# A change to a kernel

A Trainium2 kernel in raw Bass. Each change is traced through the code before it is run; then its result is given, and at the end why.

## The inputs

From the reference program:

~~~python
kernel_name = 'mk_adaln_d1_jaxref_r8_327db2'
_drawn_inputs = setup_inputs
def setup_inputs(seed: int=0):
    np.random.seed(seed)
    _w = jnp.asarray
    def _L0_attn_setup():
        import jax, jax.numpy as jnp
        import numpy as np
        N_HEADS = 16
        PALACE_PERIOD = 8
        def _palace_mask(T, inter_palace_weight):
            idx = jnp.arange(T) % PALACE_PERIOD
            intra = idx[:, None] == idx[None, :]
            w = jax.nn.sigmoid(inter_palace_weight)
            return jnp.where(intra, jnp.float32(1.0), w)
        key = jax.random.key(seed)
        B, T, D = (2, 256, 128)
        x = jax.random.normal(key, (B, T, D), dtype=jnp.float32)
        inter_palace_weight = jnp.array(0.1, dtype=jnp.float32)
        return {'x': x, 'inter_palace_weight': inter_palace_weight}
    _L0_attn_in = _L0_attn_setup()
    def _L0_ffn_setup():
        import jax, jax.numpy as jnp
        import numpy as np
        B, L, D = (2, 256, 128)
        E = 15
        H = D * 1
        K = 3
        T = 1.0
        key = jax.random.key(seed)
        ks = jax.random.split(key, 12)
        s = 0.02
        return {'x': jax.random.normal(ks[0], (B, L, D), dtype=jnp.float32), 'router_W': jax.random.normal(ks[1], (D, E), dtype=jnp.float32) * s, 'router_b': jnp.zeros((E,), dtype=jnp.float32), 'sW1': jax.random.normal(ks[2], (D, H), dtype=jnp.float32) * s, 'sb1': jnp.zeros((H,), dtype=jnp.float32), 'sW2': jax.random.normal(ks[3], (H, D), dtype=jnp.float32) * s, 'sb2': jnp.zeros((D,), dtype=jnp.float32), 'eW1': jax.random.normal(ks[4], (E, D, H), dtype=jnp.float32) * s, 'eb1': jnp.zeros((E, H), dtype=jnp.float32), 'eW2': jax.random.normal(ks[5], (E, H, D), dtype=jnp.float32) * s, 'eb2': jnp.zeros((E, D), dtype=jnp.float32)}
    _L0_ffn_in = _L0_ffn_setup()
    _L0_c = _w((lambda *s: np.random.randn(*s).astype(np.float32) * 0.05)(2, 128))
    _L0_wmod = _w((lambda *s: np.random.randn(*s).astype(np.float32) * 0.05)(128, 6 * 128) * 128 ** (-0.5))
    _d = {'L0_attn_x': _L0_attn_in['x'], 'L0_attn_inter_palace_weight': _L0_attn_in['inter_palace_weight'], 'L0_ffn_router_W': _L0_ffn_in['router_W'], 'L0_ffn_router_b': _L0_ffn_in['router_b'], 'L0_ffn_sW1': _L0_ffn_in['sW1'], 'L0_ffn_sb1': _L0_ffn_in['sb1'], 'L0_ffn_sW2': _L0_ffn_in['sW2'], 'L0_ffn_sb2': _L0_ffn_in['sb2'], 'L0_ffn_eW1': _L0_ffn_in['eW1'], 'L0_ffn_eb1': _L0_ffn_in['eb1'], 'L0_ffn_eW2': _L0_ffn_in['eW2'], 'L0_ffn_eb2': _L0_ffn_in['eb2'], 'L0_c': _L0_c, 'L0_wmod': _L0_wmod}
    _x0 = _d['L0_attn_x']
    _d['L0_attn_x'] = jax.random.normal(jax.random.fold_in(jax.random.key(seed), 1), (2, 1024, 128), dtype=_x0.dtype)
    del _x0
    return _d
def setup_inputs(seed=0):
    import zlib
    import numpy as np
    out = dict(_drawn_inputs(seed))
    spreads = {'L0_ffn_router_b': (0.0, 0.8),
     'L0_ffn_sb1': (0.0, 0.8),
     'L0_ffn_sb2': (0.0, 0.287),
     'L0_ffn_eb1': (0.0, 0.8),
     'L0_ffn_eb2': (0.0, 0.8)}
    factors = {'L0_ffn_router_W': 8.0,
     'L0_ffn_sW1': 7.359,
     'L0_ffn_sW2': 5.814,
     'L0_ffn_eW1': 8.0,
     'L0_ffn_eW2': 8.0}
    for name, (base, spread) in spreads.items():
        noise = np.random.default_rng([zlib.crc32(name.encode()), seed]).standard_normal(out[name].shape)
        drawn = base * np.exp(spread * noise) if base else spread * noise
        out[name] = jnp.asarray(drawn.astype(out[name].dtype))
    for name, factor in factors.items():
        out[name] = (out[name] * factor).astype(out[name].dtype)
    return out
~~~

## The kernel

This version passes the check below. Parts that the changes do not touch are left out, as marked.

~~~python
from contextlib import ExitStack
import concourse.bass as bass
from concourse import mybir
F32 = mybir.dt.float32
BF16 = mybir.dt.bfloat16
I32 = mybir.dt.int32
U32 = mybir.dt.uint32
ALU = mybir.AluOpType
ACT = mybir.ActivationFunctionType
AX = mybir.AxisListType
RMAX = bass.bass_isa.ReduceOp.max
B, T, D = 2, 1024, 128
H, HD = 16, 8
C = 8
M = T // C
E, K = 15, 3
NT = B * T
TILES = B * C
HG = B * H
G = 4
EPS = 1e-5
SCALE = HD ** -0.5
SAFE_EXPONENT = 60.0
ROUNDING = 1.001
# ... lines 25 to 31 stand in the diff
BODY = 2 * SEC
OUT_AT = 6
H2T_AT, LOGIT_AT, CWT_AT = 12, 20, SEC + 18
SLOTS = 3
CH = 512
HALVES = T // CH
FCH = T // CH
# ... lines 39 to 41 left out
def adaln_block(nc, x, ipw, router_w, router_b, sw1, sb1, sw2, sb2, ew1, eb1, ew2, eb2, cvec, wmod, out,
                force_exact=False):
    ctx = ExitStack()
    with ctx:
        def sb(name, shape, dt=F32):
            return ctx.enter_context(nc.sbuf_tensor(name, shape, dt))
        def ps(name, shape):
            return ctx.enter_context(nc.psum_tensor(name, shape, F32))
        def sem(name):
            return ctx.enter_context(nc.semaphore(name))
        x_sb = sb("x_sb", [128, C, B * D])
        h_sb = sb("h_sb", [128, C, B * D])
        attn = sb("attn", [128, C, B * D])
        hT = sb("hT", [128, NT])
        hw = sb("hw", [128, T])
        rem = sb("rem", [128, 2, T])
        part = sb("part", [128, B, PARTS, 2, T], BF16)
        keys = [sb(f"keys{j}", [KROWS, G, T], BF16) for j in range(2)]
        qry = [sb(f"qry{j}", [KROWS, G, 2, T], BF16) for j in range(2)]
        val = [sb(f"val{j}", [128, C, G, 32]) for j in range(2)]
        prob = [sb(f"prob{j}", [128, G, T]) for j in range(2)]
        oT = sb("oT", [128, T])
        rden = sb("rden", [128, C, G])
# ... lines 65 to 67 left out
        cT = sb("cT", [128, B])
        sil = sb("sil", [128, 4, B])
        silb = sb("silb", [128, B, 128])
        wm = sb("wm", [128, 6 * D])
# ... lines 72 to 77 stand in the diff
        rstd = sb("rstd", [128, B, 3, C])
        rint = sb("rint", [128, B, 2, C], I32)
        reach = sb("reach", [128, 8])
        flag = sb("flag", [128, 1], I32)
        shift = sb("shift", [128, HG, C])
        srem = sb("srem", [128, B * 128])
        spart1 = sb("spart1", [128, PARTS], BF16)
        spart = sb("spart", [128, PARTS, B * 128], BF16)
# ... lines 86 to 89 left out
        b2r = sb("b2r", [E, D])
        w1 = [sb(f"w1_{k}", [128, D]) for k in range(3)]
        w2 = [sb(f"w2_{k}", [128, D]) for k in range(3)]
# ... lines 93 to 98 left out
        ws1 = sb("ws1", [128, D])
        ws2 = sb("ws2", [128, D])
        bs1 = sb("bs1", [128, 1])
        free = part[:].rearrange("p b a s t -> p (b a s t)").bitcast(F32)
        cwb = [free[:, k * T:(k + 1) * T] for k in range(3)]
        cwr = [free[0:1, (3 + k) * T:(4 + k) * T] for k in range(3)]
        cwT = rem[0:E]
        hid = prob[0][:].rearrange("p q (a t) -> p (q a) t", t=CH)
        gat = prob[1][:].rearrange("p q (a t) -> p (q a) t", t=CH)
# ... lines 108 to 136 stand in the diff
        opnd = [sem("opnd0"), sem("opnd1")]
        val_ok = [sem("val_ok0"), sem("val_ok1")]
        filled = sem("filled")
# ... lines 140 to 159 left out
        ffn_mm = sem("ffn_mm")
        ffT_ok = sem("ffT_ok")
        y_mm = sem("y_mm")
# ... lines 163 to 169 stand in the diff
            extra = {H2T_AT: "h2T", LOGIT_AT: "logit", CWT_AT: "cwT"} if last else {}
            told = []
            for j in range(2):
                section = [("score", j, u // G, u % G) for u in range(G * C)]
                section.insert(OUT_AT, ("none" if first and j == 0 else "turn", j, 0, 0))
                told += section
            for at in sorted(extra):
                told.insert(at, (extra[at], 0, 0, 0))
            return told
        FIRST, MIDDLE, LAST = uses(first=True), uses(), uses(last=True)
        def fill_count(it, r, body):
            return BODY * it - (0 if body is FIRST else 1) + sum(u[0] != "none" for u in body[:r + 1])
        def exp_count(it, units):
            return G * STEPS * it + units
        def pv_count(it, step, half):
            return HALVES * STEPS * it - HALVES + HALVES * step + half + 1
        def evac_count(it, j, half):
            return 2 * HALVES * it - HALVES + HALVES * j + half + 1
        def norm_count(it, j):
            return 2 * it + j
        def chunk(b, m, q):
            return FALL * b + FCH * m + q
# ... lines 192 to 197 stand in the diff
            if hi - lo > 1:
                with eng.Fori(lo, hi) as i:
                    for k in range(3):
                        work(i, k)
            else:
                for k in range(3):
                    work(lo, k)
# ... lines 205 to 214 stand in the diff
                sp.dma_start(b2c[:, 0:1], sb2.rearrange("(h o) -> h o", o=1)).then_inc(ld_ffn, 16)
                sp.dma_start(b2r[:], eb2).then_inc(ld_ffn, 16)
                sp.dma_start(ws1[:], sw1).then_inc(ld_ffn, 16)
                sp.dma_start(ws2[:], sw2).then_inc(ld_ffn, 16)
                sp.dma_start(bs1[:], sb1.rearrange("(h o) -> h o", o=1)).then_inc(ld_ffn, 16)
# ... lines 220 to 275 stand in the diff
                    load_group(it, j)
            def load_row(b, e, k):
                sp.dma_start(cwr[k], cw_d[b, bass.ds(e, 1), :]).then_inc(row_ld[k], 16)
# ... lines 279 to 282 left out
            for b in range(B):
# ... lines 284 to 294 left out
                with sp.Fori(1, E // 3) as i:
# ... lines 296 to 301 left out
            for b in range(B):
                sp.wait_ge(y_ok, b + 1)
                sp.dma_start(out_v[b], h_sb[:, :, cols(b)]).then_inc(out_wr, 16)
            sp.wait_ge(out_wr, 16 * B)
        @block.gpsimd
        def _(pool):
# ... lines 308 to 318 left out
            for j in range(2):
                last = nc.gpsimd.memset(val[j][:, :, :, HD:HD + 1], 1.0)
            last.then_inc(consts, 1)
            for j in range(2):
                last = nc.gpsimd.memset(keys[j][:], 1.0)
            last.then_inc(consts, 1)
# ... lines 325 to 341 stand in the diff
                    copy_values(it, j)
            def spread(b, i, k):
                pool.wait_ge(row_ld[k], 16 * (E // 3 * b + i + 1))
                pool.wait_ge(pool_seq, 3 + E * b + 3 * i + k)
                nc.gpsimd.tensor_tensor(spare[:], ones[0:1, 0:1], ones[0:1, 0:1], ALU.mult).then_inc(pool_seq, 1)
                nc.gpsimd.partition_broadcast(cwb[k], cwr[k], 128).then_inc(cwb_ok, 1)
# ... lines 348 to 350 left out
            def weight(i, k):
                spread(0, i, k)
                for q in range(FCH):
# ... lines 354 to 357 left out
                    nc.gpsimd.tensor_tensor(gat[:, 2 * k + q], hid[:, 2 * k + q], cwb[k][:, q * CH:(q + 1) * CH],
                                            ALU.mult).then_inc(gat_ok, 1)
            experts(pool, 0, 0, E // 3, weight)
            def spread1(i, k):
                pool.wait_ge(gat_ok, RING + chunk(1, 3 * i + k - 1, 0))
                spread(1, i, k)
# ... lines 364 to 391 stand in the diff
                act.wait_ge(lsub, b + 1)
                nc.scalar.activation(lg[:, b, 1], lg[:, b, 0], ACT.Exp).then_inc(lexp, 1)
            def weights_to_sbuf(b, src):
                nc.scalar.activation(cwT[:, b], src[0:E, :], ACT.Copy).then_inc(cwT_ok, 1)
            def exps(it, body):
                for r, (kind, j, c, q) in enumerate(body):
                    if kind in ("none", "turn", "logit"):
                        continue
                    act.wait_ge(filled, fill_count(it, r, body))
                    if kind == "h2T":
                        h2_to_sbuf(0, slot[r % SLOTS])
                    elif kind == "cwT":
                        weights_to_sbuf(0, slot[r % SLOTS])
                    else:
                        step = C * j + c
                        if q == 0 and not (body is FIRST and step < 2):
                            act.wait_ge(pv_done, pv_count(it, step - 1, HALVES - 1))
                        nc.scalar.activation(prob[c % 2][:, q, :], slot[r % SLOTS][:], ACT.Exp,
                                             scale=SCALE).then_inc(exp_done, 1)
# ... lines 411 to 413 left out
            with act.Fori(1, ITERS - 1) as it:
                exps(it, MIDDLE)
            exps(ITERS - 1, LAST)
            def hidden(b, m, at, bias, after=None):
                for q in range(FCH):
# ... lines 419 to 421 left out
                    nc.scalar.activation(hid[:, at + q], up_bank[(at + q) % UPB], ACT.Relu,
                                         bias=bias).then_inc(hid_ok, 1)
# ... lines 424 to 448 left out
        def _(dve):
            seq = [0]
            v = nc.vector
            def link(ins):
                seq[0] += 1
                ins.then_inc(dve_seq, 1)
                dve.wait_ge(dve_seq, seq[0])
            dve.wait_ge(act_exp, 2)
            link(v.tensor_scalar(sil[:, 1], sil[:, 0], 1.0, None, ALU.add))
            link(v.reciprocal(sil[:, 2], sil[:, 1]))
            link(v.tensor_tensor(sil[:, 3], sil[:, 2], cT[:], ALU.mult))
            dve.wait_ge(consts, 2)
            for b in range(B):
                v.tensor_scalar(silb[:, b], ones[:], sil[:, 3, b:b + 1], None, ALU.mult).then_inc(silu_ok, 1)
            link(v.tensor_scalar(wcol[:, 1:2], wcol[:, 1:2], 1.0, None, ALU.add))
            v.reciprocal(wcol[:, 2:3], wcol[:, 1:2]).then_inc(silu_ok, 1)
            def statistics(src, b):
                for c in range(C):
                    last = v.bn_stats(stats[:, c], src[:, c, cols(b)])
                link(last)
                for c in range(C):
                    last = v.bn_aggr(mv[:, b, c], stats[:, c])
                link(last)
                var, y, t = rstd[:, b, 0], rstd[:, b, 1], rstd[:, b, 2]
                link(v.tensor_scalar(var, mv[:, b, :, 1], EPS, None, ALU.add))
                link(v.tensor_scalar(rint[:, b, 0], var.bitcast(I32), 1, None, ALU.logical_shift_right))
                link(v.tensor_scalar(rint[:, b, 1], rint[:, b, 0], -1.0, float(0x5F3759DF), ALU.mult, ALU.add))
                link(v.tensor_copy(y, rint[:, b, 1].bitcast(F32)))
                for _ in range(3):
# ... lines 478 to 502 stand in the diff
                link(v.tensor_scalar(dst, dst, 0.0, 2.0, ALU.is_ge, ALU.mult))
                link(v.scalar_tensor_tensor(dst, dst, -1.0, tmp, ALU.add, ALU.mult))
            def cut(b):
                for half in range(HALVES):
                    at = slice(half * CH, (half + 1) * CH)
                    src = hT[:, b * T + half * CH:b * T + (half + 1) * CH]
# ... lines 509 to 532 stand in the diff
            limit = 1.0 if force_exact else -SAFE_EXPONENT / SCALE
            v.tensor_scalar(flag[:], reach[:, 4:5], limit, None, ALU.is_lt).then_inc(flag_ok, 1)
# ... lines 535 to 557 stand in the diff
                v.tensor_copy(spart[:, 0], sT).then_inc(ex_seq, 1)
                dve.wait_ge(ex_seq, 1)
                v.tensor_tensor(srem[:], sT, spart[:, 0], ALU.subtract).then_inc(ex_seq, 1)
                dve.wait_ge(ex_seq, 2)
# ... lines 562 to 568 stand in the diff
            link(v.tensor_copy(gbT[:, 2], gbT[:, 0]))
            link(v.tensor_scalar(gbT[:, 3], gbT[:, 0], b2c[:, 0:1], None, ALU.mult))
            def take_sums(it, j):
                for half in range(HALVES):
                    dve.wait_ge(pv_done, pv_count(it, C * j, half))
                    v.tensor_copy(oT[:, half * CH:(half + 1) * CH],
                                  acc[:, half * CH:(half + 1) * CH]).then_inc(evac, 1)
            def divide(it, j, count, src):
                dve.wait_ge(filled, count)
                sums = src[:].rearrange("m (c q k) -> m c q k", c=C, q=G)
                link(v.reciprocal(rden[:], sums[:, :, :, HD]))
                at = G * HD * (2 * it + j - 1)
                v.tensor_tensor(attn[:, :, at:at + G * HD].rearrange("m c (q d) -> m c q d", q=G),
                                sums[:, :, :, 0:HD], rden[:].unsqueeze(3).broadcast_to((128, C, G, HD)),
                                ALU.mult).then_inc(norm_done, 1)
            def residual(b):
                a = attn[:, :, cols(b)]
                link(v.tensor_tensor(a, a, over_classes(mod[:, 2, cols(b)]), ALU.mult))
                link(v.tensor_tensor(a, a, x_sb[:, :, cols(b)], ALU.add))
            def route(b, src):
                def over_tiles(row):
                    return row.unsqueeze(1).broadcast_to((128, C, E))
                def over_experts(col):
                    return col.unsqueeze(2).broadcast_to((128, C, E))
# ... lines 593 to 596 left out
                v.tensor_tensor(l0, l0, over_experts(lred[:, b, 0]), ALU.subtract).then_inc(lsub, 1)
                dve.wait_ge(lexp, b + 1)
                link(v.tensor_reduce(lred[:, b, 1], l1, AX.X, ALU.add))
                link(v.reciprocal(lred[:, b, 2], lred[:, b, 1]))
                link(v.tensor_tensor(l0, l1, over_experts(lred[:, b, 2]), ALU.mult))
                for c in range(C):
                    last = v.max(top[:, b, c], l0[:, c])
                link(last)
                for c in range(C):
                    last = v.max_index(topi[:, b, c], top[:, b, c], l0[:, c])
                link(last)
                link(v.tensor_copy(topf[:, b], topi[:, b]))
                link(v.tensor_tensor(l1, over_tiles(iota[:]), over_experts(topf[:, b, :, 0]), ALU.is_equal))
                for k in range(1, K):
                    link(v.tensor_tensor(l2, over_tiles(iota[:]), over_experts(topf[:, b, :, k]), ALU.is_equal))
                    link(v.tensor_tensor(l1, l1, l2, ALU.add))
                v.tensor_tensor(l3, l0, l1, ALU.mult).then_inc(cw_ok, 1)
            for it in range(ITERS):
                body = FIRST if it == 0 else LAST if it == ITERS - 1 else MIDDLE
                for j in range(2):
# ... lines 617 to 619 left out
                    r = body.index(("turn", j, 0, 0))
                    divide(it, j, fill_count(it, r, body), slot[r % SLOTS])
                    if (it, j) == (ITERS // 2, 0):
# ... lines 623 to 629 stand in the diff
                        route(0, slot[r % SLOTS])
            take_sums(ITERS, 0)
            divide(ITERS, 0, fill_count(ITERS - 1, len(LAST), LAST) + 1, slot[2])
# ... lines 633 to 639 stand in the diff
                dve.wait_ge(hid_ok, UPB + chunk(1, 0, q) + 1)
                dve.wait_ge(l2_done, RING + FALL)
                v.tensor_copy(gat[:, q + 4], hid[:, q + 4]).then_inc(gat_ok, 1)
            def weight(i, k):
                dve.wait_ge(cwb_ok, E + 3 * i + k + 1)
                for q in range(FCH):
# ... lines 646 to 648 left out
                    v.tensor_tensor(gat[:, 2 * k + q], hid[:, 2 * k + q], cwb[k][:, q * CH:(q + 1) * CH],
                                    ALU.mult).then_inc(gat_ok, 1)
            experts(dve, 1, 0, E // 3, weight)
            for b in range(B):
                dve.wait_ge(y_mm, b + 1)
                v.tensor_tensor(h_sb[:, :, cols(b)], attn[:, :, cols(b)],
                                slot[b][:].rearrange("m (c d) -> m c d", c=C), ALU.add).then_inc(y_ok, 1)
        @block.tensor
        def _(pe):
            mm = nc.tensor.matmul
            def turn(dst, src, lo=0, hi=C):
                for c in range(lo, hi):
# ... lines 661 to 672 stand in the diff
                for half in range(HALVES):
                    turn(slot[b], lambda c: h_sb[:, c, cols(b)], half * C // HALVES,
                         (half + 1) * C // HALVES).then_inc(hT_mm, 1)
            def scores(dst, j, q, c, rows):
                k_c = keys[j][0:rows, q, c * M:(c + 1) * M]
                for half in range(HALVES):
                    lo, hi = half * CH, (half + 1) * CH
                    cuts = [(lo, hi, 1)]
                    if lo <= c * M < hi:
                        cuts = [(lo, c * M, 1), (c * M, (c + 1) * M, 0), ((c + 1) * M, hi, 1)]
                    for a, z, s in cuts:
                        if z > a:
                            last = mm(dst[:, a:z], k_c, qry[j][0:rows, q, s, a:z], start=True, stop=True)
# ... lines 686 to 699 stand in the diff
                last.then_inc(shiftT_mm, 1)
                pe.wait_ge(spart_ok, 2)
            def weigh(jv, cp, half):
                for q in range(G):
                    last = mm(acc[32 * q:32 * q + 32, half * CH:(half + 1) * CH], val[jv][:, cp, q, :],
                              prob[cp % 2][:, q, half * CH:(half + 1) * CH], start=cp == 0, stop=cp == C - 1,
                              tile_position=(0, 32 * q))
                last.then_inc(pv_done, 1)
            def logits(b, dst):
                for c in range(C):
                    last = mm(dst[:, 16 * c:16 * c + E], hT[:, b * T + c * M:b * T + (c + 1) * M], rw[:],
                              start=True, stop=True)
                return last
            def turn_weights(b, dst):
                return turn(dst[0:E], lambda c: lg[:, b, 3, c])
            def free_slot(it, r, body):
# ... lines 716 to 722 left out
                kind, j = body[p][0:2]
                if kind == "turn":
# ... lines 725 to 733 left out
            def attend(it, body):
                for r, (kind, j, c, q) in enumerate(body):
                    if kind == "none":
                        continue
                    dst = slot[r % SLOTS]
                    free_slot(it, r, body)
                    if kind == "turn":
                        pe.wait_ge(evac, evac_count(it, j, HALVES - 1))
                        turn(dst, lambda c: oT[:, c * M:(c + 1) * M]).then_inc(filled, 1)
                    elif kind == "h2T":
                        pe.wait_ge(h_ok, 3)
                        turn(dst, lambda c: h_sb[:, c, cols(0)]).then_inc(filled, 1)
                    elif kind == "logit":
                        pe.wait_ge(h2T_ok, 1)
                        pe.wait_ge(ld_ffn, 112)
                        logits(0, dst).then_inc(filled, 1)
                    elif kind == "cwT":
                        pe.wait_ge(cw_ok, 1)
                        turn_weights(0, dst).then_inc(filled, 1)
                    if kind != "score":
                        continue
                    if c == 0 and q == 0:
                        pe.wait_ge(opnd[j], 16 * (KEY_LOADS + QUERY_LOADS + SHIFT_LOADS) * (it + 1))
                    scores(dst, j, q, c, KROWS).then_inc(filled, 1)
                    step = C * j + c
                    if q % 2 == 1 and not (body is FIRST and step == 0):
                        half, cp, jp = q // 2, (c - 1) % C, j if c else 1 - j
                        if half == 0:
                            pe.wait_ge(exp_done, exp_count(it, G * step))
                            if cp == 0:
                                pe.wait_ge(val_ok[jp], it + 1)
# ... lines 765 to 772 stand in the diff
            attend(ITERS - 1, LAST)
            pe.wait_ge(exp_done, exp_count(ITERS, 0))
            for half in range(HALVES):
                weigh(1, C - 1, half)
            def up(b, m, at, w, fresh=False):
                for q in range(FCH):
                    n = chunk(b, m, q)
                    pe.wait_ge(hid_ok, UPB + n - q if fresh else n + 1)
                    mm(up_bank[(at + q) % UPB], w[:], hT[:, b * T + q * CH:b * T + (q + 1) * CH],
                       start=True, stop=True).then_inc(l1_done, 1)
            def down(b, m, at, w, start=False):
                for q in range(FCH):
                    pe.wait_ge(gat_ok, RING + chunk(b, m, q) + 1)
                    mm(acc[:, q * CH:(q + 1) * CH], w[:], gat[:, at + q], start=start, stop=False).then_inc(l2_done, 1)
            def loaded(b, i, k):
                pe.wait_ge(w_ld[k], 48 * (E // 3 * b + i + 1))
            def routed(b, i, k, last=False):
                if not last:
# ... lines 791 to 794 left out
            def close(b):
                for q in range(FCH):
                    last = mm(acc[:, q * CH:(q + 1) * CH], b2r[:], cwT[:, b, q * CH:(q + 1) * CH], start=False, stop=True)
                last.then_inc(ffn_mm, 1)
# ... lines 799 to 801 left out
            pe.wait_ge(evac, evac_count(ITERS, 0, HALVES - 1))
            turn(slot[2], lambda c: oT[:, c * M:(c + 1) * M]).then_inc(filled, 1)
# ... lines 804 to 807 left out
            pe.wait_ge(h_ok, 4)
            turn(slot[2], lambda c: h_sb[:, c, cols(1)]).then_inc(h2T_mm, 1)
            experts(pe, 0, 2, 3, lambda i, k: routed(0, i, k))
            pe.wait_ge(h2T_ok, 2)
            logits(1, slot[2]).then_inc(logit_mm, 1)
            experts(pe, 0, 3, 4, lambda i, k: routed(0, i, k))
            pe.wait_ge(cw_ok, 2)
            turn_weights(1, slot[2]).then_inc(cwT_mm, 1)
# ... lines 816 to 827 left out
            for b in range(B):
                pe.wait_ge(ffT_ok, FCH * (b + 1))
                turn(slot[b], lambda c: hT[:, b * T + c * M:b * T + (c + 1) * M]).then_inc(y_mm, 1)
# ... lines 831 to 849 left out
~~~

## The check

Each version is built for the chip and then run in the instruction-level simulator with its race detector on. The run must end, and the outputs must be finite and agree with the reference within bounds. A version can fail by a data race, a semaphore race, a deadlock, NaN or inf, wrong values, a read of memory that it has not written, or a refusal by the build. The simulator fills memory that was never written with NaN and refuses most reads of bytes that still belong to an earlier tile. The race detector takes semaphore waits and drains, with what follows from them, as order. Queue order serves between TensorE's matmuls and transposes, except in the row-tile case below; on another engine it does not order a compute instruction's write after an earlier compute instruction's read, whatever the distance. It also counts as data races, when nothing orders them, two engines on one PSUM bank and 32-partition quadrant, reads included; two matmuls from different row tiles of one tiling mode into one bank and quadrant; and two Pool instructions in which different Q7 cores both read or both write the same 16 partitions, the cores being counted from each operand's start partition. A wait on an engine's compute instruction covers its earlier compute instructions. Most reads of SBUF or PSUM bytes last written under another tensor's name are refused, padding included.

## Change 1, to the kernel above

~~~diff
--- before.py
+++ after.py
@@ -25,7 +25,8 @@
 PARTS = 3
 ROWS = PARTS * PARTS * HD
 KROWS = ROWS + PARTS
-KEY_LOADS, QUERY_LOADS, SHIFT_LOADS = PARTS * PARTS, PARTS, 2
+NG = HG // G
+KEY_LOADS, QUERY_LOADS, SHIFT_LOADS = PARTS, 1, 2
 STEPS = 2 * C
 ITERS = HG // G // 2
 SEC = G * C + 1
@@ -72,6 +73,9 @@
         mod = sb("mod", [128, 5, B * D])
         modt = sb("modt", [128, B * D])
         gbT = sb("gbT", [128, 4, B])
+        modT = sb("modT", [128, 3, B])
+        aff = sb("aff", [128, 3, B])
+        wmp = sb("wmp", [128, 2 * D])
         wcol = sb("wcol", [128, 3])
         stats = sb("stats", [128, C, 6])
         mv = sb("mv", [128, B, C, 2])
@@ -108,29 +112,37 @@
         slot = [ps(f"slot{k}", [128, T]) for k in range(SLOTS)]
         acc = ps("acc", [128, T])
         up_bank = [slot[0][:, 0:CH], slot[0][:, CH:T], slot[1][:, 0:CH]]
-        part_d = nc.dram_tensor("part_d", (HG, PARTS, HD, 2, T), BF16, kind="Internal").ap()
+        key_d = nc.dram_tensor("key_d", (NG, PARTS, HD, G, T), BF16, kind="Internal").ap()
+        qry_d = nc.dram_tensor("qry_d", (NG, PARTS, HD, G, 2, T), BF16, kind="Internal").ap()
         shift_d = nc.dram_tensor("shift_d", (PARTS, HG, T), BF16, kind="Internal").ap()
         cw_d = nc.dram_tensor("cw_d", (B, E, T), F32, kind="Internal").ap()
-        ld_mod = sem("ld_mod")
+        ld_c = sem("ld_c")
+        ld_wm = sem("ld_wm")
         ld_x = [sem("ld_x0"), sem("ld_x1")]
         ld_ffn = sem("ld_ffn")
         consts = sem("consts")
         act_exp = sem("act_exp")
         silu_ok = sem("silu_ok")
+        wmp_ok = sem("wmp_ok")
         mod_mm = sem("mod_mm")
+        mod_ok = sem("mod_ok")
+        ca1_ok = sem("ca1_ok")
+        aff_ok = sem("aff_ok")
+        reach_ok = sem("reach_ok")
         h_ok = sem("h_ok")
+        hmod_ok = sem("hmod_ok")
         hT_mm = sem("hT_mm")
         hT_ok = sem("hT_ok")
+        hw_ok = sem("hw_ok")
         rem_ok = sem("rem_ok")
         cut_a = sem("cut_a")
         cut_v = sem("cut_v")
-        part_wr = [sem("part_wr0"), sem("part_wr1")]
+        part_wr = [sem(f"part_wr{k}") for k in range(3)]
         flag_ok = sem("flag_ok")
         ex_ld = sem("ex_ld")
         ex_mm = sem("ex_mm")
         ex_max = sem("ex_max")
         ex_seq = sem("ex_seq")
-        mod_used = sem("mod_used")
         shiftT_mm = sem("shiftT_mm")
         spart_ok = sem("spart_ok")
         shift_wr = sem("shift_wr")
@@ -163,7 +175,6 @@
         y_ok = sem("y_ok")
         out_wr = sem("out_wr")
         dve_seq = sem("dve_seq")
-        act_seq = sem("act_seq")
         pool_seq = sem("pool_seq")
         block = ctx.enter_context(nc.Block())
         def uses(last=False, first=False):
@@ -192,6 +203,22 @@
         def exact_wanted(eng):
             eng.wait_ge(flag_ok, 1)
             return eng.value_load(flag[0:1, 0:1], min_val=0, max_val=1)
+        PART_WRITES = [2 * PARTS, 2 * PARTS, 2 * PARTS]
+        def write_part(eng, b, p, lo, hi, signal):
+            eng.wait_ge(cut_v, 8 * b + (5, 6, 8)[p])
+            if b == 0:
+                eng.wait_ge(cut_a, (3, 4, 4)[p])
+            src = part[32 * lo:32 * hi, b, p]
+            lo, hi = NG // B * b + lo, NG // B * b + hi
+            eng.dma_start(key_d[lo:hi, p].rearrange("n d q t -> n (d q) t"), src[:, 0]).then_inc(signal, 16)
+            eng.dma_start(qry_d[lo:hi, p].rearrange("n d q s t -> n (d q) (s t)"),
+                          src.rearrange("f s t -> f (s t)")).then_inc(signal, 16)
+        def in_groups(row):
+            return row.rearrange("p (n q d) -> p n d q", q=G, d=HD)
+        def grouped(row):
+            return row.rearrange("p (n d q) -> p n d q", q=G, d=HD)
+        def over_classes(row):
+            return row.unsqueeze(1).broadcast_to((128, C, D))
         def cols(b):
             return slice(b * D, (b + 1) * D)
         def experts(eng, b, lo, hi, work):
@@ -205,10 +232,10 @@
         @block.sync
         def _(sp):
             with nc.allow_non_contiguous_dma(reason="small transposed vectors"):
-                sp.dma_start(cT[:], cvec.rearrange("b d -> d b")).then_inc(ld_mod, 16)
-                sp.dma_start(wcol[:, 0:1], ipw.partition_broadcast(128)).then_inc(ld_mod, 16)
+                sp.dma_start(cT[:], cvec.rearrange("b d -> d b")).then_inc(ld_c, 16)
                 sp.dma_start(x_sb[:, :, cols(0)], x[0].rearrange("(m c) d -> m c d", c=C)).then_inc(ld_x[0], 16)
-                sp.dma_start(wm[:], wmod).then_inc(ld_mod, 16)
+                sp.dma_start(wcol[:, 0:1], ipw.partition_broadcast(128)).then_inc(ld_c, 16)
+                sp.dma_start(wm[:], wmod).then_inc(ld_wm, 16)
                 sp.dma_start(x_sb[:, :, cols(1)], x[1].rearrange("(m c) d -> m c d", c=C)).then_inc(ld_x[1], 16)
                 sp.dma_start(rw[:], router_w).then_inc(ld_ffn, 16)
                 sp.dma_start(rb[:], router_b.partition_broadcast(128)).then_inc(ld_ffn, 16)
@@ -220,56 +247,50 @@
             def write_shift():
                 sp.dma_start(shift_d.rearrange("p (b h) (c m) -> p b (h c) m", b=B, c=C).rearrange("p b q m -> q p b m"),
                              spart[:].rearrange("q p (b m) -> q p b m", b=B)).then_inc(shift_wr, 16)
-            def write_parts(b):
-                for p in range(PARTS):
-                    sp.wait_ge(cut_v, 8 * b + (5, 6, 8)[p])
-                    sp.wait_ge(cut_a, 4 * b + (3, 4, 4)[p])
-                    sp.dma_start(part_d[b * H:(b + 1) * H, p],
-                                 part[:, b, p].rearrange("f s t -> f (s t)")).then_inc(part_wr[b], 16)
-            def load_keys(dst, g, n, signal):
+            def load_keys(dst, n, signal):
                 for a in range(PARTS):
-                    for r in range(PARTS):
-                        at = HD * (PARTS * a + r)
-                        sp.dma_start(dst[at:at + HD, 0:n], part_d[bass.ds(g, n), a, :, 0].rearrange("g d t -> d g t")
-                                     ).then_inc(signal, 16)
-            def load_queries(dst, g, n, signal):
-                src = part_d[bass.ds(g, n)].rearrange("g p d s t -> (p d) g (s t)")
-                for r in range(PARTS):
-                    at = PARTS * HD * r
-                    sp.dma_start(dst[at:at + PARTS * HD, 0:n].rearrange("k g s t -> k g (s t)"), src
-                                 ).then_inc(signal, 16)
+                    at = HD * PARTS * a
+                    src = key_d[bass.ds(n, 1), a].rearrange("n d q t -> n d (q t)")
+                    sp.dma_start(dst[at:at + PARTS * HD].rearrange("k q t -> k (q t)"),
+                                 src.broadcast_to((PARTS, HD, G * T))).then_inc(signal, 16)
+            def load_queries(dst, n, signal):
+                src = qry_d[bass.ds(n, 1)].rearrange("n p d q s t -> n (p d) (q s t)")
+                sp.dma_start(dst[0:ROWS].rearrange("k q s t -> k (q s t)"),
+                             src.broadcast_to((PARTS, PARTS * HD, G * 2 * T))).then_inc(signal, 16)
             def load_group(it, j):
-                g = 2 * G * it + G * j
+                n = 2 * it + j
                 for s in range(2):
-                    sp.dma_start(qry[j][ROWS:KROWS, :, s], shift_d[:, bass.ds(g, G)]).then_inc(opnd[j], 16)
-                load_keys(keys[j], g, G, opnd[j])
-                load_queries(qry[j], g, G, opnd[j])
+                    sp.dma_start(qry[j][ROWS:KROWS, :, s], shift_d[:, bass.ds(G * n, G)]).then_inc(opnd[j], 16)
+                load_keys(keys[j], n, opnd[j])
+                load_queries(qry[j], n, opnd[j])
+            for p in range(PARTS):
+                write_part(sp, 0, p, 0, 1, part_wr[0])
             sp.wait_ge(spart_ok, 1)
             write_shift()
-            write_parts(0)
             exact = exact_wanted(sp)
             with sp.If(exact > 0):
-                sp.wait_ge(part_wr[0], 16 * PARTS)
-                sp.wait_ge(part_wr[1], 16 * PARTS)
-                with sp.Fori(0, HG) as g:
-                    sp.wait_ge(ex_max, C * g + C)
-                    load_keys(keys[0], g, 1, ex_ld)
-                    load_queries(qry[0], g, 1, ex_ld)
+                for wr, n in zip(part_wr, PART_WRITES):
+                    sp.wait_ge(wr, 16 * n)
+                with sp.Fori(0, NG) as n:
+                    sp.wait_ge(ex_max, G * C * n + C)
+                    load_keys(keys[0], n, ex_ld)
+                    load_queries(qry[0], n, ex_ld)
                 sp.wait_ge(ex_max, C * HG + C)
                 sp.wait_ge(shift_wr, 16)
                 sp.wait_ge(spart_ok, 2)
                 write_shift()
                 sp.wait_ge(shift_wr, 32)
             sp.wait_ge(consts, 5)
+            sp.wait_ge(part_wr[0], 16 * PART_WRITES[0])
             sp.wait_ge(shift_wr, 16)
-            sp.wait_ge(part_wr[0], 16 * PARTS)
-            for j in range(2):
-                load_group(0, j)
+            load_group(0, 0)
+            sp.wait_ge(part_wr[1], 16 * PART_WRITES[1])
+            load_group(0, 1)
             for k in range(3):
                 sp.dma_start(w1[k][:], ew1[k]).then_inc(w_ld[k], 16)
                 sp.dma_start(w2[k][:], ew2[k]).then_inc(w_ld[k], 16)
                 sp.dma_start(b1[k][:], eb1[k].rearrange("(h o) -> h o", o=1)).then_inc(w_ld[k], 16)
-            sp.wait_ge(part_wr[1], 16 * PARTS)
+            sp.wait_ge(part_wr[2], 16 * PART_WRITES[2])
             with sp.Fori(1, ITERS) as it:
                 for j in range(2):
                     sp.wait_ge(filled, BODY * it + SEC * (j + 1) - 1 - BODY)
@@ -325,17 +346,29 @@
             def copy_values(it, j):
                 at = 2 * G * HD * it + G * HD * j
                 nc.gpsimd.tensor_copy(val[j][:, :, :, 0:HD],
-                                      h_sb[:, :, bass.ds(at, G * HD)].rearrange("m c (q d) -> m c q d", q=G)
+                                      h_sb[:, :, bass.ds(at, G * HD)].rearrange("m c (d q) -> m c q d", q=G)
                                       ).then_inc(val_ok[j], 1)
-            pool.wait_ge(h_ok, 1)
+            def modulate(b):
+                pool.wait_ge(hT_mm, HALVES * (b + 1))
+                h_b = h_sb[:, :, cols(b)]
+                nc.gpsimd.tensor_tensor(h_b, h_b, over_classes(mod[:, 1, cols(b)]), ALU.mult).then_inc(hmod_ok, 1)
+                pool.wait_ge(hmod_ok, 2 * b + 1)
+                nc.gpsimd.tensor_tensor(h_b, h_b, over_classes(mod[:, 0, cols(b)]), ALU.add).then_inc(hmod_ok, 1)
+            pool.wait_ge(reach_ok, 1)
+            nc.gpsimd.tensor_copy(spart[:], spart1[:].unsqueeze(2).broadcast_to((128, PARTS, B * 128))
+                                  ).then_inc(spart_ok, 1)
+            pool.wait_ge(ca1_ok, 1)
+            modulate(0)
             pool.wait_ge(consts, 5)
+            pool.wait_ge(hmod_ok, 2)
             for j in range(2):
                 copy_values(0, j)
             for p in range(PARTS):
-                pool.wait_ge(cut_v, 8 + (5, 6, 8)[p])
-                pool.wait_ge(cut_a, 4 + (3, 4, 4)[p])
-                pool.dma_start(part_d[H:2 * H, p], part[:, 1, p].rearrange("f s t -> f (s t)")).then_inc(part_wr[1], 16)
-            pool.wait_ge(h_ok, 2)
+                write_part(pool, 0, p, 1, NG // B, part_wr[1])
+            modulate(1)
+            for p in range(PARTS):
+                write_part(pool, 1, p, 0, NG // B, part_wr[2])
+            pool.wait_ge(hmod_ok, 4)
             with pool.Fori(1, ITERS) as it:
                 for j in range(2):
                     pool.wait_ge(pv_done, pv_count(it, -C if j == 0 else 0, HALVES - 1))
@@ -364,28 +397,36 @@
             experts(pool, 1, 0, E // 3, spread1)
         @block.scalar
         def _(act):
-            seq = [0]
-            def link(ins):
-                seq[0] += 1
-                ins.then_inc(act_seq, 1)
-                act.wait_ge(act_seq, seq[0])
             act.sem_inc(hid_ok, UPB)
-            act.wait_ge(ld_mod, 48)
+            act.wait_ge(ld_c, 32)
             nc.scalar.activation(sil[:, 0], cT[:], ACT.Exp, scale=-1.0).then_inc(act_exp, 1)
             nc.scalar.activation(wcol[:, 1:2], wcol[:, 0:1], ACT.Exp, scale=-1.0).then_inc(act_exp, 1)
-            act.wait_ge(silu_ok, 3)
+            act.wait_ge(ld_wm, 16)
+            nc.scalar.activation(grouped(wmp[:]), in_groups(wm[:, 0:2 * D]), ACT.Copy).then_inc(wmp_ok, 1)
+            act.wait_ge(mod_mm, 1)
+            nc.scalar.activation(modT[:].rearrange("p k b -> p (k b)"), slot[2][:, CH:CH + 3 * B],
+                                 ACT.Copy).then_inc(mod_ok, 1)
+            nc.scalar.activation(mod[:, 0:2], acc[:, 0:CH], ACT.Copy).then_inc(mod_ok, 1)
+            act.wait_ge(mod_mm, 2)
+            nc.scalar.activation(mod[:, 2:4], acc[:, CH:T], ACT.Copy).then_inc(mod_ok, 1)
+            nc.scalar.activation(mod[:, 4], slot[2][:, 0:B * D], ACT.Copy).then_inc(mod_ok, 1)
+            act.wait_ge(aff_ok, 1)
             for b in range(B):
                 if b:
-                    act.wait_ge(cut_v, 8 * b)
+                    act.wait_ge(rem_ok, HALVES)
                 for half in range(HALVES):
                     act.wait_ge(hT_mm, HALVES * b + half + 1)
                     at = slice(half * CH, (half + 1) * CH)
                     nc.scalar.activation(hT[:, b * T + half * CH:b * T + (half + 1) * CH], slot[b][:, at],
-                                         ACT.Copy).then_inc(hT_ok, 1)
-                    link(nc.scalar.activation(hw[:, at], slot[b][:, at], ACT.Copy, scale=wcol[:, 2:3]))
-                    nc.scalar.activation(part[:, b, 0, 1, at], hw[:, at], ACT.Copy).then_inc(cut_a, 1)
-                    act.wait_ge(rem_ok, HALVES * b + half + 1)
-                    nc.scalar.activation(part[:, b, 1, 1, at], rem[:, 1, at], ACT.Copy).then_inc(cut_a, 1)
+                                         ACT.Identity, bias=modT[:, 0, b:b + 1], scale=aff[:, 0, b:b + 1]
+                                         ).then_inc(hT_ok, 1)
+                    nc.scalar.activation(hw[:, at], slot[b][:, at], ACT.Identity, bias=aff[:, 2, b:b + 1],
+                                         scale=aff[:, 1, b:b + 1]).then_inc(hw_ok, 1)
+                    if b == 0:
+                        act.wait_ge(hw_ok, half + 1)
+                        nc.scalar.activation(part[:, b, 0, 1, at], hw[:, at], ACT.Copy).then_inc(cut_a, 1)
+                        act.wait_ge(rem_ok, half + 1)
+                        nc.scalar.activation(part[:, b, 1, 1, at], rem[:, 1, at], ACT.Copy).then_inc(cut_a, 1)
             def h2_to_sbuf(b, src):
                 nc.scalar.activation(hT[:, b * T:(b + 1) * T], src[:], ACT.Copy).then_inc(h2T_ok, 1)
             def exp_logits(b):
@@ -478,25 +519,18 @@
                     link(v.tensor_tensor(t, y, y, ALU.mult))
                     link(v.scalar_tensor_tensor(t, t, -0.5, var, ALU.mult, ALU.mult))
                     link(v.scalar_tensor_tensor(y, t, 1.5, y, ALU.add, ALU.mult))
-            def over_classes(row):
-                return row.unsqueeze(1).broadcast_to((128, C, D))
-            def normalised(src, b, add_row, mul_row):
+            def normalised(src, b, reorder=False):
                 for c in range(C):
-                    last = v.tensor_scalar(h_sb[:, c, cols(b)], src[:, c, cols(b)], mv[:, b, c, 0:1],
+                    z_c, x_c = h_sb[:, c, cols(b)], src[:, c, cols(b)]
+                    if reorder:
+                        z_c, x_c = grouped(z_c), in_groups(x_c)
+                    last = v.tensor_scalar(z_c, x_c, mv[:, b, c, 0:1],
                                            rstd[:, b, 1, c:c + 1], ALU.subtract, ALU.mult)
-                link(last)
+                return last
+            def modulated(b, add_row, mul_row):
                 h_b = h_sb[:, :, cols(b)]
                 link(v.tensor_tensor(h_b, h_b, over_classes(mod[:, mul_row, cols(b)]), ALU.mult))
                 return v.tensor_tensor(h_b, h_b, over_classes(mod[:, add_row, cols(b)]), ALU.add)
-            def take_modulation(ks):
-                for b in range(B):
-                    for k in ks:
-                        src = (acc, slot[2])[b][:, k * D:(k + 1) * D]
-                        if k in (1, 4):
-                            last = v.tensor_scalar(mod[:, k, cols(b)], src, 1.0, None, ALU.add)
-                        else:
-                            last = v.tensor_copy(mod[:, k, cols(b)], src)
-                return last
             def gate(dst, tmp):
                 link(v.tensor_scalar(tmp, dst, -1.0, 0.25, ALU.mult, ALU.max))
                 link(v.tensor_tensor(tmp, tmp, dst, ALU.max))
@@ -509,24 +543,37 @@
                     n = HALVES * b + half
                     dve.wait_ge(hT_ok, n + 1)
                     v.tensor_copy(part[:, b, 0, 0, at], src).then_inc(cut_v, 1)
-                    dve.wait_ge(cut_a, 2 * n + 1)
+                    dve.wait_ge(hw_ok, n + 1)
+                    if b:
+                        link(v.tensor_copy(part[:, b, 0, 1, at], hw[:, at]))
+                    else:
+                        dve.wait_ge(cut_a, 2 * n + 1)
                     v.tensor_tensor(rem[:, 1, at], hw[:, at], part[:, b, 0, 1, at], ALU.subtract).then_inc(rem_ok, 1)
                     dve.wait_ge(cut_v, 4 * n + 1)
                     link(v.tensor_tensor(rem[:, 0, at], src, part[:, b, 0, 0, at], ALU.subtract))
                     v.tensor_copy(part[:, b, 1, 0, at], rem[:, 0, at]).then_inc(cut_v, 1)
+                    if b:
+                        dve.wait_ge(rem_ok, n + 1)
+                        link(v.tensor_copy(part[:, b, 1, 1, at], rem[:, 1, at]))
                     dve.wait_ge(cut_v, 4 * n + 2)
                     v.tensor_tensor(part[:, b, 2, 0, at], rem[:, 0, at], part[:, b, 1, 0, at],
                                     ALU.subtract).then_inc(cut_v, 1)
-                    dve.wait_ge(cut_a, 2 * n + 2)
+                    if b == 0:
+                        dve.wait_ge(cut_a, 2 * n + 2)
                     v.tensor_tensor(part[:, b, 2, 1, at], rem[:, 1, at], part[:, b, 1, 1, at],
                                     ALU.subtract).then_inc(cut_v, 1)
             dve.wait_ge(ld_x[0], 16)
             statistics(x_sb, 0)
-            dve.wait_ge(mod_mm, 1)
-            link(take_modulation((0, 1)))
-            normalised(x_sb, 0, 0, 1).then_inc(h_ok, 1)
+            normalised(x_sb, 0, reorder=True).then_inc(h_ok, 1)
+            dve.wait_ge(mod_ok, 1)
+            link(v.tensor_scalar(aff[:, 0], modT[:, 1], 1.0, None, ALU.add))
+            v.tensor_scalar(aff[:, 1], aff[:, 0], wcol[:, 2:3], None, ALU.mult)
+            v.tensor_scalar(aff[:, 2], modT[:, 0], wcol[:, 2:3], None, ALU.mult).then_inc(aff_ok, 1)
+            dve.wait_ge(mod_ok, 2)
+            v.tensor_scalar(mod[:, 1], mod[:, 1], 1.0, None, ALU.add).then_inc(ca1_ok, 1)
+            v.tensor_reduce(reach[:, 1:2], mod[:, 0], AX.X, ALU.max, apply_absolute_value=True)
+            dve.wait_ge(ca1_ok, 1)
             link(v.tensor_reduce(reach[:, 0:1], mod[:, 1], AX.X, ALU.max, apply_absolute_value=True))
-            link(v.tensor_reduce(reach[:, 1:2], mod[:, 0], AX.X, ALU.max, apply_absolute_value=True))
             link(v.tensor_scalar(reach[:, 2:3], reach[:, 1:2], float(HD) ** 0.5, None, ALU.mult))
             link(v.scalar_tensor_tensor(reach[:, 3:4], reach[:, 0:1], float(D) ** 0.5, reach[:, 2:3], ALU.mult, ALU.add))
             link(v.scalar_tensor_tensor(reach[:, 4:5], reach[:, 3:4], -ROUNDING, reach[:, 3:4], ALU.mult, ALU.mult))
@@ -535,23 +582,20 @@
             link(v.tensor_copy(spart1[:, 0:1], reach[:, 4:5]))
             link(v.tensor_tensor(reach[:, 5:6], reach[:, 4:5], spart1[:, 0:1], ALU.subtract))
             link(v.tensor_copy(spart1[:, 1:2], reach[:, 5:6]))
-            link(v.tensor_tensor(spart1[:, 2:3], reach[:, 5:6], spart1[:, 1:2], ALU.subtract))
-            v.tensor_copy(spart[:], spart1[:].unsqueeze(2).broadcast_to((128, PARTS, B * 128))).then_inc(spart_ok, 1)
+            v.tensor_tensor(spart1[:, 2:3], reach[:, 5:6], spart1[:, 1:2], ALU.subtract).then_inc(reach_ok, 1)
+            cut(0)
             dve.wait_ge(ld_x[1], 16)
-            cut(0)
             statistics(x_sb, 1)
-            normalised(x_sb, 1, 0, 1).then_inc(h_ok, 1)
-            link(take_modulation((2, 3, 4)))
-            v.tensor_copy(gbT[:, 0], acc[:, T - B:T]).then_inc(mod_used, 1)
+            normalised(x_sb, 1, reorder=True).then_inc(h_ok, 1)
             cut(1)
             exact = exact_wanted(dve)
             with dve.If(exact > 0):
                 dve.sem_inc(ex_max, C)
-                with dve.Fori(0, HG) as g:
-                    for c in range(C):
-                        dve.wait_ge(ex_mm, C * g + c + 1)
-                        v.reduce_max(shift[:].rearrange("p g c -> p (g c)")[:, bass.ds(C * g + c, 1)],
-                                     slot[c % 2][:], AX.X, negate=True).then_inc(ex_max, 1)
+                with dve.Fori(0, NG) as n:
+                    for u in range(G * C):
+                        dve.wait_ge(ex_mm, G * C * n + u + 1)
+                        v.reduce_max(shift[:].rearrange("p g c -> p (g c)")[:, bass.ds(G * C * n + u, 1)],
+                                     slot[u % 2][:], AX.X, negate=True).then_inc(ex_max, 1)
                 dve.wait_ge(shiftT_mm, 1)
                 dve.wait_ge(shift_wr, 16)
                 sT = acc[:, 0:B * 128]
@@ -562,7 +606,9 @@
                 v.tensor_copy(spart[:, 1], srem[:]).then_inc(ex_seq, 1)
                 dve.wait_ge(ex_seq, 3)
                 v.tensor_tensor(spart[:, 2], srem[:], spart[:, 1], ALU.subtract).then_inc(spart_ok, 1)
-            dve.wait_ge(mod_used, 1)
+            dve.wait_ge(mod_ok, 4)
+            v.tensor_copy(gbT[:, 0], modT[:, 2])
+            link(v.tensor_scalar(mod[:, 4], mod[:, 4], 1.0, None, ALU.add))
             gate(mod[:, 2], modt[:])
             gate(gbT[:, 0], gbT[:, 1])
             dve.wait_ge(ld_ffn, 112)
@@ -623,7 +669,8 @@
                         dve.wait_ge(norm_done, norm_count(it, j))
                         residual(0)
                         statistics(attn, 0)
-                        normalised(attn, 0, 3, 4).then_inc(h_ok, 1)
+                        link(normalised(attn, 0))
+                        modulated(0, 3, 4).then_inc(h_ok, 1)
                     if (it, j) == (ITERS - 1, 0):
                         r = body.index(("logit", 0, 0, 0))
                         dve.wait_ge(filled, fill_count(it, r, body))
@@ -633,7 +680,8 @@
             dve.wait_ge(norm_done, norm_count(ITERS, 0))
             residual(1)
             statistics(attn, 1)
-            normalised(attn, 1, 3, 4).then_inc(h_ok, 1)
+            link(normalised(attn, 1))
+            modulated(1, 3, 4).then_inc(h_ok, 1)
             dve.wait_ge(logit_mm, 1)
             route(1, slot[2])
             for q in range(FCH):
@@ -661,12 +709,18 @@
                     last = nc.tensor.transpose(dst[:, c * M:(c + 1) * M], src(c), ident[:])
                 return last
             pe.sem_inc(l2_done, RING)
-            pe.wait_ge(ld_mod, 48)
+            pe.wait_ge(wmp_ok, 1)
             pe.wait_ge(silu_ok, 2)
-            for b, dst in enumerate((acc, slot[2])):
-                mm(dst[:, 0:CH], silb[:, b], wm[:, 0:CH], start=True, stop=True)
-                mm(dst[:, CH:5 * D], silb[:, b], wm[:, CH:5 * D], start=True, stop=True)
-            mm(acc[:, T - B:T], wm[:, 5 * D:6 * D], sil[:, 3], start=True, stop=True).then_inc(mod_mm, 1)
+            for k, w_k in enumerate((wmp[:, 0:D], wmp[:, D:2 * D], wm[:, 5 * D:6 * D])):
+                mm(slot[2][:, CH + k * B:CH + (k + 1) * B], w_k, sil[:, 3], start=True, stop=True)
+            def spread_modulation(dst, w, n):
+                for b in range(B):
+                    last = mm(dst.rearrange("p (k b d) -> p k b d", k=n, b=B)[:, :, b], silb[:, b], w,
+                              start=True, stop=True)
+                return last
+            spread_modulation(acc[:, 0:CH], wmp[:], 2).then_inc(mod_mm, 1)
+            spread_modulation(acc[:, CH:T], wm[:, 2 * D:4 * D], 2)
+            spread_modulation(slot[2][:, 0:B * D], wm[:, 4 * D:5 * D], 1).then_inc(mod_mm, 1)
             pe.wait_ge(consts, 2)
             for b in range(B):
                 pe.wait_ge(h_ok, b + 1)
@@ -686,14 +740,14 @@
                 return last
             exact = exact_wanted(pe)
             with pe.If(exact > 0):
-                pe.wait_ge(cut_a, 4 * B)
-                with pe.Fori(0, HG) as g:
-                    pe.wait_ge(ex_ld, 16 * (KEY_LOADS + QUERY_LOADS) * (g + 1))
-                    for c in range(C):
-                        pe.wait_ge(ex_max, C * g + c + C - 1)
-                        scores(slot[c % 2], 0, 0, c, ROWS).then_inc(ex_mm, 1)
+                pe.wait_ge(hw_ok, HALVES * B)
+                with pe.Fori(0, NG) as n:
+                    pe.wait_ge(ex_ld, 16 * (KEY_LOADS + QUERY_LOADS) * (n + 1))
+                    for u in range(G * C):
+                        pe.wait_ge(ex_max, G * C * n + u + C - 1)
+                        scores(slot[u % 2], 0, u // C, u % C, ROWS).then_inc(ex_mm, 1)
                 pe.wait_ge(ex_max, C * HG + C)
-                pe.wait_ge(mod_used, 1)
+                pe.wait_ge(mod_ok, 4)
                 for b in range(B):
                     last = nc.tensor.transpose(acc[:, b * 128:(b + 1) * 128],
                                                shift[:, b * H:(b + 1) * H].rearrange("p h c -> p (h c)"), ident[:])
@@ -765,8 +819,8 @@
                         if cp == 0 and not (body is FIRST and j == 0):
                             pe.wait_ge(evac, evac_count(it, j, half))
                         weigh(jp, cp, half)
-            pe.wait_ge(mod_used, 1)
-            pe.wait_ge(cut_a, 4 * B)
+            pe.wait_ge(mod_ok, 4)
+            pe.wait_ge(hw_ok, HALVES * B)
             attend(0, FIRST)
             with pe.Fori(1, ITERS - 1) as it:
                 attend(it, MIDDLE)
~~~

### Trace

1. Hunks in order.
 - Constants: `NG = 8`, `KEY_LOADS, QUERY_LOADS = 3, 1`.
 - Buffers: adds `modT`, `aff`, `wmp`, about 1 KiB per partition.
 - DRAM and semaphores: `part_d` becomes `key_d` and `qry_d`; `ld_c`, `ld_wm`, `wmp_ok`, `mod_ok`, `ca1_ok`, `aff_ok`, `reach_ok`, `hmod_ok`, `hw_ok` arrive, `part_wr` becomes three; `mod_used`, `act_seq` go.
 - Helpers: `write_part`, `in_groups`, `grouped`, `over_classes`.
 - SP: loads split, grouped operand loads, exact loop over `NG`.
 - Pool: builds `spart`, modulates `h_sb`, issues `write_part` for the rest.
 - ACT: fills `wmp`, evacuates modulation from `acc` and `slot[2]`, applies the affine while evacuating `slot[b]`; its copies into `part` remain for b=0 only.
 - DVE: reordered normalisation, `cut` makes its own `part[:, 1, 0, 1]` and `part[:, 1, 1, 1]`, reach, exact loop, gates, later `normalised` plus `modulated`.
 - PE: new modulation matmuls, exact loop, waits on `mod_ok` and `hw_ok`.

2. Channel order. `grouped(wmp[:])` receives `in_groups(wm[:, 0:2 * D])`, so columns become (n d q), n = 8, the first four n being the shift and the last four the scale. `normalised(..., reorder=True)` puts z in the same (n d q) order. After the transpose, partitions 32n to 32n+31 hold group n as (d q), which is what `key_d` as `n (d q) t` expects. `copy_values` reads `(d q) -> q d`, and `divide` writes `(q d)`, the natural order. `mod[:, 2:5]` uses natural columns of `wm`. The orders agree.

3. Modulation in PSUM. Column vectors go to `slot[2][:, 512:518]`, then `acc[:, 0:512]` signals `mod_mm` 1. ACT reads those two banks while PE writes `acc[:, 512:1024]` and `slot[2][:, 0:256]`, two other banks. ACT reads these only after `mod_mm` 2. Do engines meet in a bank? No; the bank rule in the Trainium skill's PSUM page is kept. The output view [128, 2, 128] against a moving operand [128, 256], and `mod[:, 0:2]` against `acc[:, 0:CH]`, have equal element counts; the printed lines do not settle any shape check by the builder.

4. First reads of new names. `wmp` is written before `wmp_ok`, which PE awaits, and this also covers `wm` through ACT's `ld_wm` wait. `sil[:, 3]` and `silb` precede `silu_ok` 2. `modT` is read by DVE after `mod_ok` 1; `aff[:, 0]` is linked, and `aff_ok` on the last of three instructions covers `aff[:, 1]`. ACT's own read of `modT` is ordered through `aff_ok`. `mod[:, 1]` is incremented after `mod_ok` 2 and read by Pool after `ca1_ok`. `spart1` reaches Pool through `reach_ok`. All are written and ordered.

5. Pool's in-place modulation. `modulate(0)` waits for `hT_mm` 2, so PE has finished reading z and DVE's writes are included. The second operation waits for `hmod_ok` 1, and `copy_values(0, j)` waits for 2. For b=1 the values are `hT_mm` 4, `hmod_ok` 3, and 4 before the loop. Each start partition is 0, so the cores keep their partitions. Closed.

6. `hw` and `rem` reuse. For b=1 ACT waits `rem_ok` 2. DVE's second `rem_ok` came after `cut_a` 3, so ACT's reads of both halves of `hw`, and DVE's first read, are complete; the wait itself covers DVE's second read. DVE's b=1 write of `rem[:, 1]` follows `cut_a` 4 from n=1, past ACT's last read. DVE's own reads are covered by the links in `statistics(x_sb, 1)`. Closed.

7. Counts inside `cut`. Each n increments `cut_v` four times, after `part[:, b, 0, 0]`, `part[:, b, 1, 0]`, `part[:, b, 2, 0]` and `part[:, b, 2, 1]`. So n=0 ends at 4, n=1 at 8, n=2 at 12, n=3 at 16. The self-waits `4 * n + 1` and `4 * n + 2` agree.

8. `write_part` for b=0. p=0 waits `cut_v` 5, the second half of s=0, and `cut_a` 3, ACT's second half of s=1. p=1 waits 6 and `cut_a` 4. p=2 waits `cut_v` 8, the last s=1 piece. Each source is complete. SP writes group 0, Pool groups 1 to 3; six DMAs on each semaphore match `PART_WRITES`.

9. `write_part` for b=1: is s=1 covered although the `cut_a` wait is skipped? The lines are `eng.wait_ge(cut_v, 8 * b + (5, 6, 8)[p])` and `if b == 0:`. For p=0 the threshold is 13. At n=3, DVE runs `v.tensor_copy(part[:, b, 0, 0, at], src).then_inc(cut_v, 1)`, which makes 13. Only afterwards does it wait `hw_ok` 4 and run `link(v.tensor_copy(part[:, b, 0, 1, at], hw[:, at]))`. That copy raises `dve_seq`, not `cut_v`. The `qry_d` DMA has the source `src.rearrange("f s t -> f (s t)")`, both s=0 and s=1, all 1024 columns, including `part[:, 1, 0, 1, 512:1024]`. The write comes after the increment awaited, so this wait does not order it.

10. Does another wait close it? Before this DMA Pool has passed `reach_ok`, `ca1_ok`, `consts`, `hT_mm` 4, `hmod_ok` 3 and the `cut_v`/`cut_a` waits of b=0. `hT_mm` 4 comes from PE transposes of `h_sb`, which follow DVE's `h_ok` 2, before `cut(1)`. None follows the copy of step 9. Pool never waits on `dve_seq` or `hw_ok` here. The gap stays open.

11. p=1 has the same gap. Threshold 14 is met by `part[:, 1, 1, 0]` at n=3, while `link(v.tensor_copy(part[:, b, 1, 1, at], rem[:, 1, at]))` follows. Threshold 14 does cover the p=0 copy, but Pool has already issued the p=0 DMA. p=2 waits 16, the final piece, and is sound.

12. Operand loads. Keys use three DMAs of 24 rows, queries one of 72, shifts two: 6 × 16 per group, as PE's wait computes. Key part a in row 24a+8r+d meets query part r in the same row, over all nine part pairs. Groups 0 and 1 await `part_wr[0]` and `[1]`, later ones `part_wr[2]`. These counts hold.

13. Exact branch and PSUM release. DVE seeds `ex_max` with 8; SP awaits 32n+8 and PE 32n+u+7, which frees the slot used by u−2. The end value 264 matches. PE's `hw_ok` 4 covers ACT's reads of `slot[0]` and `slot[1]`, and `mod_ok` 4 covers `acc` and `slot[2]`. No cycle appears: `cut(0)` needs only ACT and PE for b=0, and `h_ok` 2 follows it.

14. Weighing. The unordered pair is DVE's write of `part[:, 1, 0, 1, 512:1024]` against Pool's `qry_d` DMA for p=0, followed by the p=1 pair. They lie on the ordinary path, and the missing order does not depend on the flag. DMA start latency may let the bytes arrive in time, so wrong or unwritten data is only possible, while the lack of order holds on every schedule. The forecast is a data race.

Verdict before the run: it fails with a data race (chance of passing: 6 in 100).

### Result

The version failed with a data race.

~~~text
RaceCondition: Single-core race (core 0)
READ(part) without proper synchronization with prior op WRITE(part) which is DVE instruction #117, but this READ is only synchronized with DVE instructions through #116. The current op is SDMA packets on SWDGE queue 0 (qPoolDynamic) engines 6,7,8,9 (#7 on engine 0).
Prior Instruction I-1677 : DVE TensorCopy wait:S[hw_ok]>=4 out=[dt.bfloat16@part_set+7680:[[12288, 128], [1, 512]]] in=[dt.float32@hw_set+512:[[1024, 128], [1, 512]]]  update:S[dve_seq]++1
Current Instruction I-489 :  PL DMACopy out=[dt.bfloat16@qry_d_set+786432:[[196608, 4], [2048, 32], [1, 2048]]] in=[dt.bfloat16@part_set+6144:[[12288, 128], [1, 1], [1, 2048]]] queue=qPoolDynamic mode=Copy oob_is_err=True cce_op=AluOpType.bypass single_packet=False ant_dge_precooked=False  update:S[part_wr2]+=16
~~~

## Trying a fix

Steps 9 and 11 hold. Prior I-1677, DVE #117, is the `link` copy at `hw_ok` 4 into `part[:, 1, 0, 1, 512:1024]`. Current I-489 is Pool's `qry_d` DMA for p=0, released through #116, the `cut_v` 13 copy. Thresholds for b=1 must pass both linked copies, p=1 included.

~~~diff
--- before.py
+++ after.py
@@ -206,5 +206,5 @@
         PART_WRITES = [2 * PARTS, 2 * PARTS, 2 * PARTS]
         def write_part(eng, b, p, lo, hi, signal):
-            eng.wait_ge(cut_v, 8 * b + (5, 6, 8)[p])
+            eng.wait_ge(cut_v, 8 * b + (5 + b, 6 + 2 * b, 8)[p])
             if b == 0:
                 eng.wait_ge(cut_a, (3, 4, 4)[p])
~~~

For b=1 the waits become 14, 16 and 16; b=0 keeps 5, 6 and 8. Count 14 follows the linked p=0 copy. Count 16 follows the linked p=1 copy and both p=2 pieces. DVE reaches 16 without needing these DMAs, so no cycle arises, and no semaphore total changes. The increment to 15 follows DVE's own wait for 14, so it is no semaphore race. The remaining risk is a later fault hidden by this early stop. Chance of passing: 79 in 100.

The patched version passed the check.

The run confirms that the patched waits order the reported pair, though the patched version was not run on a chip. It tested no 14 or 16 alone. The patch cures the fault. For p=1 it adds one count more than needed: 15 already follows the linked copy, so 16 gives up the overlap of those DMAs with DVE's last subtraction. SP's b=0 calls keep their waits, and no other printed place needs mending.

## Why change 1 failed

The deciding rule is in the check: the order must come through a wait or a drain that covers the write, or follow from such, and of DVE's own compute instructions a wait on one covers only that one and earlier ones. Before the change, `pool.wait_ge(cut_a, 4 + (3, 4, 4)[p])` covered ACT's s=1 copies. A chip would be exposed too: the Trainium skill's DMA page says DMA engines do not wait on semaphores, so the source is protected only by what the issuer has waited for, and a DVE copy that lands after the DMA's read leaves in `qry_d` whatever `part` held before.

The trace in hindsight. The forecast of a data race was right. Step 9 decided it, and step 10 ruled out other orderings. Step 11's second gap, p=1 with threshold 14, is real in the code but was not reported; the patched version waits for 16 there and does not have it. The run of the patched version shows that the build accepted the shapes left open in step 3. The results do not test step 13's exact branch by themselves, but its counts 32n+8, 32n+u+7 and 264 recount correctly.

To carry over. When a copy moves to another engine and its old wait is dropped, check that the semaphore still awaited is raised after the moved copy, or that another wait orders the consumer after it, for every plane that the consuming DMA reads, including copies that signal only a private sequence semaphore.
